# A change to a kernel

A Trainium2 kernel in Tile for eight cores. Each change is traced through the code before it is run; then its result is given, and at the end why.

## The inputs

From the reference program:

~~~python
kernel_name = 'mk_adaln_d2_jaxref_r4_e0c72a'
~~~

The reference program's inputs, by name, type and shape, before any split over the cores:

~~~text
L0_attn_x: bfloat16 [2, 2048, 256]
L0_attn_W_kv_down: bfloat16 [256, 128]
L0_attn_W_k_up: bfloat16 [128, 256]
L0_attn_W_v_up: bfloat16 [128, 256]
L0_attn_W_q: bfloat16 [256, 256]
L0_attn_W_q_rope: bfloat16 [256, 32]
L0_attn_W_k_rope: bfloat16 [128, 32]
L0_attn_W_o: bfloat16 [256, 256]
L0_ffn_gate_w: bfloat16 [256, 8]
L0_ffn_gate_b: bfloat16 [8]
L0_ffn_w1: bfloat16 [8, 256, 256]
L0_ffn_b1: bfloat16 [8, 256]
L0_ffn_w2: bfloat16 [8, 256, 256]
L0_ffn_b2: bfloat16 [8, 256]
L0_ffn_w3: bfloat16 [8, 256, 256]
L0_ffn_b3: bfloat16 [8, 256]
L0_c: bfloat16 [2, 256]
L0_wmod: bfloat16 [256, 1536]
L1_attn_W_A: bfloat16 [16, 256]
L1_attn_W_V: bfloat16 [256, 256]
L1_attn_W_O: bfloat16 [256, 256]
L1_attn_b_O: bfloat16 [256]
L1_ffn_W_r: bfloat16 [256, 256]
L1_ffn_W_k: bfloat16 [256, 256]
L1_ffn_W_v: bfloat16 [256, 256]
L1_ffn_mu_r: bfloat16 [256]
L1_ffn_mu_k: bfloat16 [256]
L1_c: bfloat16 [2, 256]
L1_wmod: bfloat16 [256, 1536]
~~~

## The kernel

This version passes the check below.

~~~python
from contextlib import ExitStack
import ml_dtypes
import numpy as np
from concourse import mybir
import concourse.bass as bass
BF = mybir.dt.bfloat16
F16 = mybir.dt.float16
F32 = mybir.dt.float32
F32R = mybir.dt.float32r
A = mybir.ActivationFunctionType
ALU = mybir.AluOpType
AX = mybir.AxisListType
G8 = [list(range(8))]
SHIFT = 16.0
ISQ = float(1.0 / np.sqrt(48.0))
EPS = 1e-5
KR = 64
NSEM = 32
NB = 8
def input_shard_spec():
    heads = (None, ("core_b", "hbm"))
    return {
        "L0_attn_x": ("core_a", None, None),
        "L0_c": ("core_a", None),
        "L1_c": ("core_a", None),
        "L0_attn_W_q": heads,
        "L0_attn_W_k_up": heads,
        "L0_attn_W_v_up": heads,
    }
def _rope_tables():
    inv = (np.float32(1.0) / np.power(np.float32(10000.0), np.arange(0, 32, 2, dtype=np.float32) / np.float32(32))).astype(np.float32)
    fr = np.outer(np.arange(2048, dtype=np.float32), inv).astype(np.float32)
    c, s = np.cos(fr).astype(np.float32), np.sin(fr).astype(np.float32)
    cc = np.concatenate([c, c], -1).reshape(16, 128, 32).transpose(1, 0, 2)
    ss = np.concatenate([-s, s], -1).reshape(16, 128, 32).transpose(1, 0, 2)
    return np.ascontiguousarray(np.stack([cc, ss], 1)).astype(np.float32)
def kernel(tc, ins, outs):
    with ExitStack() as es:
        _body(es, tc, tc.nc, ins, outs[0])
def _body(es, tc, nc, ins, out):
    ins = {k: v[tuple(slice(None) for _ in v.shape)] for k, v in ins.items()}
    V = nc.vector
    shp = es.enter_context(tc.sbuf_pool(name="shared", bufs=1))
    def sh(name, shape, dt=F32):
        return shp.tile(shape, dt, name=name)
    osend = [sh(f"osend{c}", [128, 8, 128], F16) for c in range(2)] * 2
    orv = sh("orv", [128, 4, 8, 128], F16)
    zs, zall = sh("zs", [8, 3]), sh("zall", [8, 8, 3])
    vs, vall = sh("vs", [128, 16]), sh("vall", [128, 8, 16])
    wl = [sh(f"wl{i}", [128, 8, 2, 256], BF) for i in range(3)]
    ze = sh("ze", [16, 512], BF)
    zst, zstall = sh("zst", [16, 2]), sh("zstall", [16, 8, 2])
    bds, bdr = sh("bds", [128, 8], BF), sh("bdr", [128, 8, 8], BF)
    ys = [sh(f"ys{c}", [128, 256], BF) for c in range(4)]
    fs, fall = sh("fs", [8, 1]), sh("fall", [8, 8, 1])
    redo = sh("redo", [1, 1], mybir.dt.int32)
    shared = [orv, zall, vall, zstall, bdr, fall] + wl
    cc = es.enter_context(tc.collective(replica_groups=G8, shared_outs=[t[:] for t in shared], sems=NSEM))
    es.enter_context(tc.manual_schedule())
    semi = [0]
    def a2a(dst, src):
        s = cc.sems[semi[0]]
        semi[0] += 1
        i = cc.remote_dma_broadcast_einops(dst, src, remote_sem=s, rearrange="R p S f -> S p R f")
        cc.wait_inc(s, i, acquire=[dst])
    def ag(dst, src, block=False):
        s = cc.sems[semi[0]]
        semi[0] += 1
        i = cc.remote_dma_broadcast_einops(dst, src, remote_sem=s, repeat="R p f -> S p R f")
        cc.wait_inc(s, i, acquire=[dst], block_collective=block)
    pid = nc.partition_id()
    tabs = {}
    def table(name, data):
        if name not in tabs:
            h = nc.inline_tensor(data, name=name)
            tabs[name] = h[tuple(slice(None) for _ in data.shape)]
        return tabs[name]
    X = dict(osend=osend, orv=orv, zs=zs, zall=zall, vs=vs, vall=vall, wl=wl, ze=ze, zst=zst, zstall=zstall, bds=bds, bdr=bdr, ys=ys, a2a=a2a, ag=ag, pid=pid, table=table, redo=redo)
    with ExitStack() as e1:
        _pass(e1, tc, nc, ins, out, X, False)
    flag = nc.values_load(redo[0:1, 0:1], min_val=0, max_val=1 << 20)
    with tc.If(flag > 0):
        V.memset(orv[0:8, 0, 0, 0:1], 0.0)
        for t in (wl[0], ys[0], ys[1], ys[2], ys[3]):
            V.memset(t[0:8].rearrange("p e k o -> p (e k o)")[:, 0:1] if t is wl[0] else t[0:8, 0:1], 0.0)
        V.tensor_copy(fs[:], orv[0:8, 0, 0, 0:1])
        ag(fall[:], fs[:], block=True)
        with ExitStack() as e2:
            _pass(e2, tc, nc, ins, out, X, True)
def _pass(es, tc, nc, ins, out, X, safe):
    V, S_, P_, T_ = nc.vector, nc.scalar, nc.gpsimd, nc.tensor
    osend, orv, zs, zall, vs, vall, wl, ze, zst, zstall, bds, bdr, ys, a2a, ag, pid, table = (X[k] for k in "osend orv zs zall vs vall wl ze zst zstall bds bdr ys a2a ag pid table".split())
    cp = es.enter_context(tc.sbuf_pool(name="const", bufs=1))
    up_ = es.enter_context(tc.sbuf_pool(name="upool", bufs=4))
    w1p = es.enter_context(tc.sbuf_pool(name="work1", bufs=1))
    wp = es.enter_context(tc.sbuf_pool(name="work", bufs=2))
    ees = es.enter_context(ExitStack())
    ep = ees.enter_context(tc.sbuf_pool(name="early", bufs=1))
    ewm = ees.enter_context(tc.sbuf_pool(name="ewm", bufs=1))
    ew1p = ees.enter_context(tc.sbuf_pool(name="ew1", bufs=1))
    ewp = ees.enter_context(tc.sbuf_pool(name="ework", bufs=2))
    pp = ees.enter_context(tc.sbuf_pool(name="pexp", bufs=4))
    zdp = es.enter_context(tc.tile_pool(name="zdram", bufs=1, space=bass.MemoryType.DRAM))
    ps = es.enter_context(tc.psum_pool(name="ps_s", bufs=2))
    po = es.enter_context(tc.psum_pool(name="ps_o", bufs=1))
    pw = es.enter_context(tc.psum_pool(name="ps_w", bufs=3))
    def ct(name, shape, dt=F32):
        return cp.tile(shape, dt, name=name)
    def et(name, shape, dt=F32):
        return ep.tile(shape, dt, name=name)
    def lt(name, shape, dt=F32):
        return lp_.tile(shape, dt, name=name)
    def wt(name, shape, dt=F32):
        return wp.tile(shape, dt, name=name, tag=name)
    def ew1(name, shape, dt=F32):
        return ew1p.tile(shape, dt, name=name, tag=name)
    def ewt(name, shape, dt=F32):
        return ewp.tile(shape, dt, name=name, tag=name)
    def pwt(shape, dt=F32):
        return pw.tile(shape, dt, name="w", tag="w")
    def pst(shape, dt=F32):
        return ps.tile(shape, dt, name="S", tag="S")
    mm = T_.matmul
    orecv = [orv[:, c] for c in range(4)]
    wl1f = wl[1][:].rearrange("p e k o -> p (e k o)")
    wl0f = wl[0][:].rearrange("p e k o -> p (e k o)")
    v1r = wl1f[:, 0:2048].rearrange("p (r f) -> p r f", r=8)
    cvr = wl1f[:, 2048:4096].rearrange("p (r f) -> p r f", r=8)
    zeall = wl[2][0:16].rearrange("p e k o -> p e (k o)")
    y2 = orv[:].rearrange("p c r f -> p (c r f)").bitcast(BF).rearrange("p (c r f) -> p c r f", c=2, r=8)
    yr = [wl0f[:, 2048 * c:2048 * c + 2048].rearrange("p (r f) -> p r f", r=8) for c in range(2)] + [y2[:, c] for c in range(2)]
    M = {}
    nc.scalar.preload_act_table_set("natural_log_exp_and_others")
    b4 = (pid // 4) * 4
    rr = pid % 4
    def ident(name, dt):
        h = table(name + "_tab", np.eye(128, dtype=np.float32 if dt == F32 else ml_dtypes.bfloat16))
        t = ct(name, [128, 128], dt)
        nc.scalar.dma_start(out=t[:], in_=h)
        return t
    c_sb = ct("c_sb", [4, 128], BF)
    nc.sync.dma_start(out=c_sb[0:2, :], in_=ins["L0_c"][0].rearrange("(k p) -> k p", k=2))
    nc.sync.dma_start(out=c_sb[2:4, :], in_=ins["L1_c"][0].rearrange("(k p) -> k p", k=2))
    idb = ident("idb", BF)
    xx = et("xx", [128, 16, 256], BF)
    xv = ins["L0_attn_x"][0].rearrange("(t p) d -> p t d", p=128)
    nc.sync.dma_start(out=xx[:, 0:4, :], in_=xv[:, 0:4, :])
    wm0 = ewm.tile([128, 2, 1536], BF, name="wm0", tag="wm")
    w0r = ins["L0_wmod"].rearrange("(k p) n -> p k n", k=2)
    nc.sync.dma_start(out=wm0[:, :, 0:512], in_=w0r[:, :, 0:512])
    wkd = et("wkd", [128, 2, 128], BF)
    nc.scalar.dma_start(out=wkd[:], in_=ins["L0_attn_W_kv_down"].rearrange("(k p) n -> p k n", k=2))
    up = et("up", [128, 160], BF)
    nc.scalar.dma_start(out=up[:, 0:64], in_=ins["L0_attn_W_k_up"])
    nc.scalar.dma_start(out=up[:, 64:96], in_=ins["L0_attn_W_k_rope"])
    nc.scalar.dma_start(out=up[:, 96:160], in_=ins["L0_attn_W_v_up"])
    wq = et("wq", [128, 2, 96], BF)
    nc.sync.dma_start(out=wq[:, :, 0:64], in_=ins["L0_attn_W_q"].rearrange("(k p) n -> p k n", k=2))
    nc.sync.dma_start(out=wq[:, :, 64:96], in_=ins["L0_attn_W_q_rope"].rearrange("(k p) n -> p k n", k=2))
    idf = ident("idf", F32)
    cmask = ct("cmask", [128, 128], BF)
    cm = np.where(np.arange(128)[None, :] >= np.arange(128)[:, None], 0.0, -1e30).astype(ml_dtypes.bfloat16)
    nc.sync.dma_start(out=cmask[:], in_=table("cm_tab", cm))
    rope = et("rope", [128, 2, 16, 32])
    rtab = table("rope_tab", _rope_tables())
    nc.sync.dma_start(out=rope[:, :, 0:4], in_=rtab[:, :, 0:4])
    nc.sync.dma_start(out=xx[:, 4:8, :], in_=xv[:, 4:8, :])
    nc.sync.dma_start(out=rope[:, :, 4:16], in_=rtab[:, :, 4:16])
    nc.sync.dma_start(out=xx[:, 8:12, :], in_=xv[:, 8:12, :])
    nc.sync.dma_start(out=wm0[:, :, 512:1536], in_=w0r[:, :, 512:1536])
    nc.sync.dma_start(out=xx[:, 12:16, :], in_=xv[:, 12:16, :])
    xo = ct("xo", [128, 4, 256], BF)
    nc.sync.dma_start(out=xo[:], in_=ins["L0_attn_x"][0].rearrange("(c r p) d -> p r c d", c=4, r=4)[:, bass.ds(rr, 1), :, :].rearrange("p r c d -> p (r c) d"))
    wo = ct("wo", [128, 4, 256], BF)
    V.memset(wo[:], 0.0)
    wor = ins["L0_attn_W_o"].rearrange("(g h d) n -> h d g n", g=4, h=4)
    for h in range(4):
        nc.sync.dma_start(out=wo[32 * h:32 * h + 16, :, :], in_=wor[h])
    gwb = et("gwb", [128, 2, 8], BF)
    nc.sync.dma_start(out=gwb[:], in_=ins["L0_ffn_gate_w"].rearrange("(k p) e -> p k e", k=2))
    gbb = ct("gbb", [8, 1], BF)
    nc.sync.dma_start(out=gbb[:], in_=ins["L0_ffn_gate_b"].unsqueeze(1))
    brow = et("brow", [48, 128], BF)
    for i in range(3):
        nc.sync.dma_start(out=brow[16 * i:16 * i + 16, :], in_=ins[f"L0_ffn_b{i + 1}"].rearrange("e (k p) -> (e k) p", k=2))
    for i in range(3):
        w = wl[i]
        for k in range(2):
            nc.sync.dma_start(out=w[:, :, k, :], in_=ins[f"L0_ffn_w{i + 1}"].rearrange("e (k p) o -> k p e o", k=2)[k])
    b3r = ct("b3r", [128, 2048], BF)
    nc.sync.dma_start(out=b3r[:], in_=ins["L0_ffn_b3"].rearrange("e o -> (e o)").partition_broadcast(128))
    raw = {}
    for n in ("L1_attn_W_V", "L1_attn_W_O", "L1_ffn_W_r", "L1_ffn_W_k", "L1_ffn_W_v"):
        raw[n] = et("raw_" + n, [128, 2, 256], BF)
        nc.sync.dma_start(out=raw[n][:], in_=ins[n].rearrange("(f p) n -> p f n", f=2))
    wa_raw = et("wa_raw", [16, 256], BF)
    nc.sync.dma_start(out=wa_raw[:], in_=ins["L1_attn_W_A"])
    mu_raw = et("mu_raw", [4, 128], BF)
    nc.sync.dma_start(out=mu_raw[0:2, :], in_=ins["L1_ffn_mu_r"].rearrange("(k p) -> k p", k=2))
    nc.sync.dma_start(out=mu_raw[2:4, :], in_=ins["L1_ffn_mu_k"].rearrange("(k p) -> k p", k=2))
    bor = et("bor", [128, 256], BF)
    nc.sync.dma_start(out=bor[:], in_=ins["L1_attn_b_O"].partition_broadcast(128))
    sel = ct("sel", [16, 4])
    seltab = np.zeros((8, 16, 4), np.float32)
    for i in range(8):
        for hq in range(4):
            seltab[i, 4 * (i % 4) + hq, hq] = 1.0
    nc.sync.dma_start(out=sel[:], in_=table("sel_tab", seltab.reshape(128, 4))[bass.ds(pid * 16, 16)])
    epsT = ct("epsT", [128, 1])
    V.memset(epsT[:], EPS)
    onesb = ct("onesb", [128, 128], BF)
    V.memset(onesb[:], 1.0)
    omean = ct("omean", [128, 128])
    V.memset(omean[:], 1.0 / 256.0)
    qkp = [et(f"qkp{i}", [128, 4, 2, 2, 128], F32R) for i in range(1)]
    vaug = et("vaug", [128, 16, 4, 32], F16)
    for i in range(1):
        for o in (0, 112):
            P_.memset(qkp[i][:, :, :, :, o:o + 16].bitcast(F32), 0.0)
            P_.memset(qkp[i][:, :, 1, :, o:o + 1].bitcast(F32), 1.0)
            P_.memset(qkp[i][:, :, 0, :, o:o + 1].bitcast(F32), -SHIFT * float(np.sqrt(48.0)))
    P_.memset(vaug[:, 0:4, :, 16:32], 1.0)
    P_.memset(vaug[:, 4:16, :, 16:32], 1.0)
    for c in range(2):
        P_.memset(osend[c][:], 0.0)
    QTc = {}
    KT = [et(f"KT{i}", [128, 2048], F32R) for i in range(2)]
    def rstd_of(o, var, tmp):
        S_.activation(tmp, var, A.Ln, bias=epsT[0:var.shape[0], :])
        S_.activation(o, tmp, A.Exp, scale=-0.5)
    pt = pwt([128, 4], BF)
    T_.transpose(pt[:], c_sb[:], idb[0:4, 0:4])
    cT = ct("cT", [128, 4])
    V.tensor_copy(cT[:], pt[:])
    ce = ct("ce", [128, 4])
    S_.activation(ce[:], cT[:], A.Exp, scale=-1.0)
    V.tensor_scalar(ce[:], ce[:], 1.0, None, ALU.add)
    V.reciprocal(ce[:], ce[:])
    sc_ = ct("sc_", [128, 4])
    V.tensor_tensor(sc_[:], cT[:], ce[:], ALU.mult)
    shl = ct("shl", [128, 2, 4], BF)
    V.tensor_copy(shl[:, 0, :], sc_[:])
    V.tensor_tensor(shl[:, 1, :], sc_[:], shl[:, 0, :], ALU.subtract)
    shb = et("shb", [128, 2, 4, 128], BF)
    P_.tensor_copy(shb[:], shl[:].unsqueeze(3).to_broadcast([128, 2, 4, 128]))
    def modcols(name, wm, layer, blocks):
        p = pwt([128, 16])
        for j in blocks:
            n = 0
            for k in range(2):
                for hl in range(2):
                    mm(p[:, j:j + 1], wm[:, k, 128 * j:128 * j + 128], shl[:, hl, 2 * layer + k:2 * layer + k + 1], start=(n == 0), stop=(n == 3))
                    n += 1
        t = ct(name, [128, 12])
        for j0, j1 in ((0, 4), (6, 12)):
            n = [j for j in blocks if j0 <= j < j1]
            if n:
                V.tensor_copy(t[:, n[0]:n[-1] + 1], p[:, n[0]:n[-1] + 1])
        return t
    def modrow(name, wm, layer, idx, mul=1.0):
        p = pwt([128, 256])
        n = 0
        for k in range(2):
            for hl in range(2):
                mm(p[:], shb[:, hl, 2 * layer + k, :], wm[:, k, 256 * idx:256 * idx + 256], start=(n == 0), stop=(n == 3))
                n += 1
        t = ct(name, [128, 256])
        clampg(t[:], p[:], [128, 256], mul)
        return t
    def clampg(o, g, shape, mul=1.0):
        sg, ab = ew1("cg_s", [128, 256]), ew1("cg_a", [128, 256])
        sg, ab = sg[:, :shape[1]], ab[:, :shape[1]]
        V.tensor_scalar(sg, g, 0.0, 2.0 * mul, ALU.is_ge, ALU.mult)
        V.tensor_scalar(ab, g, -1.0, 0.25, ALU.mult, ALU.max)
        V.tensor_tensor(ab, g, ab, ALU.max)
        V.scalar_tensor_tensor(o, sg, -1.0 * mul, ab, ALU.add, ALU.mult)
    ptd = pwt([128, 2, 128], BF)
    for k in range(2):
        T_.transpose(ptd[:, k, :], wkd[:, k, :], idb[:])
    wdT = et("wdT", [128, 2, 128], BF)
    S_.copy(wdT[:], ptd[:])
    wfc = w1p.tile([128, 2, 2, 256], F32, name="wfc", tag="u0")
    wf = wfc[:, 0]
    V.tensor_copy(wf[:, :, 0:96], wq[:])
    pk = pwt([128, 2, 160])
    for k in range(2):
        mm(pk[:, k, :], wdT[:, k, :], up[:], start=True, stop=True)
    S_.copy(wf[:, :, 96:256], pk[:])
    def prelude(c):
        D = {}
        ts = slice(4 * c, 4 * c + 4)
        pad = qkp[0]
        evs = [S_.copy, V.tensor_copy] if c == 0 else [V.tensor_copy] * 2
        def stats(h):
            if h == 0:
                D["st"], D["mv"] = wt("st", [128, 4, 6]), wt("mv", [128, 4, 2])
            for t in (2 * h, 2 * h + 1):
                V.bn_stats(D["st"][:, t, :], xx[:, 4 * c + t, :])
            for t in (2 * h, 2 * h + 1):
                V.bn_aggr(D["mv"][:, t, :], D["st"][:, t, :])
            if h == 1:
                tmp, D["rstd"] = wt("lnt", [128, 4]), wt("rstd", [128, 4])
                rstd_of(D["rstd"][:], D["mv"][:, :, 1], tmp[:])
        def xtr():
            pxt = pwt([128, 2, 512], BF)
            for t in range(4):
                for k in range(2):
                    T_.transpose(pxt[:, k, 128 * t:128 * t + 128], xx[:, 4 * c + t, 128 * k:128 * k + 128], idb[:])
            D["xT"] = ewt("xT", [128, 2, 512], BF)
            evs[0](D["xT"][:], pxt[:])
        def proj(t):
            if t == 0:
                D["qkv"] = ewt("qkv", [128, 4, 256])
            p = pwt([128, 256])
            n = 0
            for hl in range(2):
                for k in range(2):
                    mm(p[:], D["xT"][:, k, 128 * t:128 * t + 128], whl[:, hl, k, :], start=(n == 0), stop=(n == 3))
                    n += 1
            V.scalar_tensor_tensor(D["qkv"][:, t, :], p[:], D["rstd"][:, t:t + 1], c0[:], ALU.mult, ALU.add)
        def place(eng, qs):
            qkv = D["qkv"]
            nq, q_0 = len(qs), min(qs)
            qk = qkv[:, :, 0:192].rearrange("p t (q f) -> p t q f", q=2)[:, :, q_0:q_0 + nq]
            t1, t2 = ew1(f"t1{q_0}", [128, 4, nq, 32]), ew1(f"t2{q_0}", [128, 4, nq, 32])
            rb = [rope[:, i, ts, :].unsqueeze(2).to_broadcast([128, 4, nq, 32]) for i in range(2)]
            eng.tensor_tensor(t1[:], qk[:, :, :, 64:96], rb[0], ALU.mult)
            eng.tensor_tensor(t2[:, :, :, 0:16], qk[:, :, :, 80:96], rb[1][:, :, :, 0:16], ALU.mult)
            eng.tensor_tensor(t2[:, :, :, 16:32], qk[:, :, :, 64:80], rb[1][:, :, :, 16:32], ALU.mult)
            for q in qs:
                qi = q - q_0
                src = qkv[:, :, 96 * q:96 * q + 64].rearrange("p t (a h d) -> p t a h d", a=2, h=2)
                for a in range(2):
                    eng.tensor_tensor(pad[:, :, q, a, 32:96].rearrange("p t (h d) -> p t h d", h=2), t1[:, :, qi, :].unsqueeze(2).to_broadcast([128, 4, 2, 32]), t2[:, :, qi, :].unsqueeze(2).to_broadcast([128, 4, 2, 32]), ALU.add)
                for h in range(2):
                    eng.tensor_copy(pad[:, :, q, :, 16 + 80 * h:32 + 80 * h], src[:, :, :, h])
        def vput():
            P_.tensor_copy(vaug[:, ts, :, 0:16], D["qkv"][:, :, 192:256].rearrange("p t (h d) -> p t h d", h=4))
        def tr(q, pr):
            if q == 0 and pr == 0:
                QTc[c] = [ewt(f"QT{i}", [128, 512], F32R) for i in range(2)]
            p = pwt([128, 4, 128])
            for t in range(4):
                mm(p[:, t, :], pad[:, t, q, pr, :], idr[:], start=True, stop=True)
            dst = KT[pr][:, 512 * c:512 * c + 512] if q else QTc[c][pr][:]
            evs[(pr + q) % 2](dst, p[:].rearrange("p a b -> p (a b)"))
        def rowmax():
            for t in range(4):
                T = 4 * c + t
                for pr in range(2):
                    for h in range(2):
                        nks = T // 4 + 1
                        mxs = ew1("mxs", [128, 8])
                        for kc in range(nks):
                            w = min(512, 128 * (T + 1) - 512 * kc)
                            p = pwt([128, 512])
                            last = kc == nks - 1
                            mm(p[:, 0:w], QTc[c][pr][64 * h:64 * h + KR, 128 * t:128 * t + 128], KT[pr][64 * h:64 * h + KR, 512 * kc:512 * kc + w], start=True, stop=not last)
                            if last:
                                mm(p[:, w - 128:w], cmask[:], idb[:], start=False, stop=True)
                            V.tensor_reduce(mxs[:, kc:kc + 1], p[:, 0:w], AX.X, ALU.max)
                        mx = ew1("mx", [128, 1])
                        V.tensor_reduce(mx[:], mxs[:, 0:nks], AX.X, ALU.max)
                        o = 112 * h
                        V.tensor_scalar(pad[:, t, 0, pr, o:o + 1], mx[:], -1.0, -SHIFT * float(np.sqrt(48.0)), ALU.mult, ALU.add)
            for pr in range(2):
                tr(0, pr)
            for o in (0, 112):
                V.memset(pad[:, :, 0, :, o:o + 1].bitcast(F32), -SHIFT * float(np.sqrt(48.0)))
        if c == 0:
            def rest():
                place(P_, [1])
                place(V, [0])
            def rest2():
                for pr in range(2):
                    for q in (0, 1):
                        tr(q, pr)
                vput()
                if safe:
                    rowmax()
            M["pl0"] = rest, rest2
            return [lambda: stats(0), lambda: stats(1), xtr] + [lambda t=t: proj(t) for t in range(4)] + [rest]
        return [lambda: stats(0), lambda: stats(1), xtr] + [lambda t=t: proj(t) for t in range(4)] + [lambda: (place(P_, [1]), place(V, [0]), vput()), lambda: None, lambda: None, lambda: tr(1, 0), lambda: tr(1, 1), lambda: tr(0, 0), lambda: (tr(0, 1), rowmax() if safe else None)]
    pl0 = prelude(0)
    for f in pl0[:3]:
        f()
    m0a = modcols("m0a", wm0, 0, [0, 1, 2, 3])
    ca1 = ct("ca1", [128, 2])
    V.tensor_scalar(ca1[:], m0a[:, 2:4], 1.0, None, ALU.add)
    idr = ct("idr", [128, 128], F32R)
    wc = wfc[:, 1]
    for k in range(2):
        V.tensor_scalar(wc[:, k, :], wf[:, k, :], ca1[:, k:k + 1], None, ALU.mult)
    pm = pwt([128, 256])
    for k in range(2):
        mm(pm[:], omean[:], wc[:, k, :], start=(k == 0), stop=(k == 1))
    sab = et("sab", [128, 2, 128])
    P_.tensor_copy(sab[:], m0a[:, 0:2].unsqueeze(2).to_broadcast([128, 2, 128]))
    pc = pwt([128, 256])
    for k in range(2):
        mm(pc[:], sab[:, k, :], wf[:, k, :], start=(k == 0), stop=(k == 1))
    c0 = et("c0", [128, 256])
    S_.copy(c0[:], pc[:])
    V.tensor_tensor(wc[:], wc[:], pm[:].unsqueeze(1).to_broadcast([128, 2, 256]), ALU.subtract)
    whl = et("whl", [128, 2, 2, 256], BF)
    V.tensor_copy(whl[:, 0], wc[:])
    V.tensor_tensor(whl[:, 1], wc[:], whl[:, 0], ALU.subtract)
    V.tensor_copy(idr[:], idf[:])
    x1 = ct("x1", [128, 4, 256])
    h2T = ct("h2T", [128, 2, 512], BF)
    lgT = ct("lgT", [8, 512])
    def layernorm_stats(xin, tag):
        st, mv = wt("st1" + tag, [128, 6]), wt("mv1" + tag, [128, 2])
        tmp, rstd = wt("lnt1" + tag, [128, 1]), wt("rstd1" + tag, [128, 1])
        V.bn_stats(st[:], xin)
        V.bn_aggr(mv[:], st[:])
        rstd_of(rstd[:], mv[:, 1:2], tmp[:])
        return mv, rstd
    def post(c):
        D = {}
        def a0():
            D["p"] = p = pwt([128, 256])
            for R in range(2):
                mm(p[:], orecv[c][:, bass.ds(b4 + R, 1), :].rearrange("p o t -> p (o t)"), wo[:, R, :], start=(R == 0), stop=False)
        def a():
            p = D["p"]
            for R in range(2, 4):
                mm(p[:], orecv[c][:, bass.ds(b4 + R, 1), :].rearrange("p o t -> p (o t)"), wo[:, R, :], start=False, stop=(R == 3))
            t = wt("xt", [128, 256])
            V.tensor_tensor(t[:], p[:], M["ga0"][:], ALU.mult)
            V.tensor_tensor(x1[:, c, :], t[:], xo[:, c, :], ALU.add)
            D["mv"], D["rstd"] = layernorm_stats(x1[:, c, :], "")
        def b():
            D["hn"] = wt("hn", [128, 256])
            V.tensor_scalar(D["hn"][:], x1[:, c, :], D["mv"][:, 0:1], D["rstd"][:], ALU.subtract, ALU.mult)
        def d():
            ph = pwt([128, 2, 128])
            for k in range(2):
                T_.transpose(ph[:, k, :], D["hn"][:, 128 * k:128 * k + 128], idf[:])
            D["hT"] = wt("hT", [128, 2, 128])
            V.tensor_copy(D["hT"][:], ph[:])
            for k in range(2):
                P_.tensor_scalar(h2T[:, k, 128 * c:128 * c + 128], D["hT"][:, k, :], M["cb1"][:, k:k + 1], M["m0b"][:, 6 + k:7 + k], ALU.mult, ALU.add)
        def e():
            pl = pwt([8, 128])
            for k in range(2):
                mm(pl[:], M["gw"][:, k, :], D["hT"][:, k, :], start=(k == 0), stop=(k == 1))
            V.tensor_scalar(lgT[:, 128 * c:128 * c + 128], pl[:], M["lb"][:], None, ALU.add)
        return [a0, a, b, d, e]
    def setup0():
        M["m0b"] = m0b = modcols("m0b", wm0, 0, [6, 7, 8, 9, 10, 11])
        M["cb1"] = cb1 = ct("cb1", [128, 2])
        V.tensor_scalar(cb1[:], m0b[:, 8:10], 1.0, None, ALU.add)
    def setup0b():
        m0b = M["m0b"]
        M["gb0"] = gb0 = ct("gb0", [128, 2])
        clampg(gb0[:], m0b[:, 10:12], [128, 2])
    def setup1():
        gwf = et("gwf", [128, 2, 8])
        V.tensor_copy(gwf[:], gwb[:])
        M["gw"] = gw = ct("gw", [128, 2, 8])
        for k in range(2):
            V.tensor_scalar(gw[:, k, :], gwf[:, k, :], M["cb1"][:, k:k + 1], None, ALU.mult)
        plb = pwt([8, 1])
        for k in range(2):
            mm(plb[:], gwf[:, k, :], M["m0b"][:, 6 + k:7 + k], start=(k == 0), stop=(k == 1))
        M["lb"] = lb = ct("lb", [8, 1])
        V.tensor_tensor(lb[:], plb[:], gbb[:], ALU.add)
        M["wm1"] = ewm.tile([128, 2, 1536], BF, name="wm1", tag="wm")
        nc.sync.dma_start(out=M["wm1"][:], in_=ins["L1_wmod"].rearrange("(k p) n -> p k n", k=2))
    def bias_setup():
        pb = pwt([128, 48], BF)
        T_.transpose(pb[:], brow[:], idb[0:48, 0:48])
        M["bT"] = ct("bT", [128, 48])
        V.tensor_copy(M["bT"][:], pb[:])
        V.tensor_scalar(b3r[:], b3r[:], -1.0, None, ALU.mult)
    u3 = ct("u3", [128, 4, 8, 256], BF)
    def mlp(c0, n):
        D = {}
        na = [0]
        npt = [0]
        w = 128 * n
        def bank(shape):
            npt[0] += 1
            return pst(shape) if M["acts"] and npt[0] % 3 == 0 else pwt(shape)
        def lay(li, e):
            D[li, e] = u = up_.tile([128, 2, w], BF, name=f"u{li}", tag=f"u{li}")
            p = bank([128, 2, w])
            for ob in range(2):
                for k in range(2):
                    rhs = D[0, e][:, k, :] if li else h2T[:, k, 128 * c0:128 * c0 + w]
                    mm(p[:, ob, :], wl[li][:, e, k, 128 * ob:128 * ob + 128], rhs, start=(k == 0), stop=(k == 1))
            for ob in range(2):
                b = M["bT"][:, 16 * li + 2 * e + ob:16 * li + 2 * e + ob + 1]
                na[0] += 1
                if na[0] % 4 < M["acts"]:
                    S_.activation(u[:, ob, :], p[:, ob, :], A.Relu, bias=b)
                else:
                    V.tensor_scalar(u[:, ob, :], p[:, ob, :], b, 0.0, ALU.add, ALU.max)
        def lay3(e):
            if n == 2:
                p = bank([128, 2, 256])
                for c in range(2):
                    for k in range(2):
                        mm(p[:, c, :], D[1, e][:, k, 128 * c:128 * c + 128], wl[2][:, e, k, :], start=(k == 0), stop=(k == 1))
                V.tensor_tensor(u3[:, c0:c0 + 2, e, :], p[:], b3r[:, 256 * e:256 * e + 256].unsqueeze(1).to_broadcast([128, 2, 256]), ALU.max)
            elif e % 2:
                p = bank([128, 2, 256])
                for i in range(2):
                    for k in range(2):
                        mm(p[:, i, :], D[1, e - 1 + i][:, k, :], wl[2][:, e - 1 + i, k, :], start=(k == 0), stop=(k == 1))
                V.tensor_tensor(u3[:, c0, e - 1:e + 1, :], p[:], b3r[:, 256 * e - 256:256 * e + 256].rearrange("p (a b) -> p a b", a=2), ALU.max)
        L = []
        for t in range(12):
            if t < 8:
                L.append(lambda t=t: lay(0, t))
            if 2 <= t < 10:
                L.append(lambda t=t: lay(1, t - 2))
            if 4 <= t:
                L.append(lambda t=t: lay3(t - 4))
        return L
    def wtrans(n):
        p = pwt([128, 2, 2, 128], BF)
        for f in range(2):
            for k in range(2):
                T_.transpose(p[:, k, f, :], raw[n][:, f, 128 * k:128 * k + 128], idb[:])
        return p[:].rearrange("p k f n -> p k (f n)")
    def l1setup():
        def a():
            M["m1"] = m1 = modcols("m1", M["wm1"], 1, [0, 1, 2, 3, 6, 7, 8, 9])
            M["m1p"] = m1p = ct("m1p", [128, 12])
            V.tensor_scalar(m1p[:, 2:4], m1[:, 2:4], 1.0, None, ALU.add)
            V.tensor_scalar(m1p[:, 8:10], m1[:, 8:10], 1.0, None, ALU.add)
        def b():
            M["ga1"] = modrow("ga1", M["wm1"], 1, 2)
        def d():
            M["gb1"] = modrow("gb1", M["wm1"], 1, 5, 0.5)
        def e():
            pmu = pwt([128, 4], BF)
            T_.transpose(pmu[:], mu_raw[:], idb[0:4, 0:4])
            M["mu"], M["omu"] = ct("mu", [128, 4]), ct("omu", [128, 4])
            V.tensor_copy(M["mu"][:], pmu[:])
            V.tensor_scalar(M["omu"][:], M["mu"][:], -1.0, 1.0, ALU.mult, ALU.add)
            pwa = pwt([128, 2, 16], BF)
            for k in range(2):
                T_.transpose(pwa[:, k, :], wa_raw[:, 128 * k:128 * k + 128], idb[0:16, 0:16])
            M["waT"] = ct("waT", [128, 2, 16], BF)
            V.tensor_copy(M["waT"][:], pwa[:])
        def f():
            M["wvT"] = ct("wvT", [128, 2, 256], BF)
            S_.copy(M["wvT"][:], wtrans("L1_attn_W_V"))
        def g(n, src, row):
            M[n] = ct(n, [128, 2, 256], BF)
            V.tensor_tensor(M[n][:], wtrans(src), M[row][:].unsqueeze(1).to_broadcast([128, 2, 256]), ALU.mult)
            if row == "ga1":
                M["gbo"] = ct("gbo", [128, 256])
                P_.tensor_tensor(M["gbo"][:], M["ga1"][:], bor[:], ALU.mult)
        def h(i, n):
            a, b = ct(f"rk{i}a", [128, 2, 256], BF), ct(f"rk{i}b", [128, 2, 256], BF)
            p = wtrans(n)
            for k in range(2):
                V.tensor_scalar(a[:, k, :], p[:, k, :], M["mu"][:, 2 * i + k:2 * i + k + 1], None, ALU.mult)
                S_.activation(b[:, k, :], p[:, k, :], A.Copy, scale=M["omu"][:, 2 * i + k:2 * i + k + 1])
            M[f"rk{i}"] = (a, b)
        return [a, b, d, e, f, lambda: g("woT", "L1_attn_W_O", "ga1"), lambda: g("wcT", "L1_ffn_W_v", "gb1"), lambda: h(0, "L1_ffn_W_r"), lambda: h(1, "L1_ffn_W_k")]
    steps = [(c, kt) for c in range(4) for kt in range(4 * c + 4)]
    live = {}
    Oc = {}
    def q0of(c, kt):
        return max(0, (kt - 4 * c) * 128)
    def scores(i, pr):
        c, kt = steps[i]
        q0 = q0of(c, kt)
        S = pst([128, 2, 512])
        for h in range(2):
            mm(S[:, h, q0:], KT[pr][64 * h:64 * h + KR, 128 * kt:128 * kt + 128], QTc[c][pr][64 * h:64 * h + KR, q0:512], start=True, stop=(kt < 4 * c))
        if kt >= 4 * c:
            for h in range(2):
                mm(S[:, h, q0:q0 + 128], idb[:], cmask[:], start=False, stop=True)
        P = pp.tile([128, 2, 512], BF, name="P", tag="P")
        S_.activation(P[:, :, q0:], S[:, :, q0:], A.Exp, scale=ISQ)
        live[i, pr] = P
    def pv(i):
        c, kt = steps[i]
        q0 = q0of(c, kt)
        if kt == 0:
            Oc[c] = po.tile([128, 512], F32, name="O", tag="O")
        for h in range(4):
            mm(Oc[c][32 * h:32 * h + 32, q0:], vaug[:, kt, h, :], live[i, h // 2][:, h % 2, q0:], start=(kt == 0), stop=(kt == 4 * c + 3))
        del live[i, 0], live[i, 1]
    rng = ct("rng", [128, 4, 2])
    def normalize(c):
        oT = ew1("oT", [128, 16, 32])
        V.transpose(oT[:].rearrange("p a b -> p (a b)"), Oc[c][:])
        rc = wt("rc", [128, 16])
        V.reciprocal(rc[:], oT[:, :, 16])
        V.tensor_reduce(rng[:, c, 0:1], oT[:, :, 16], AX.X, ALU.min)
        V.tensor_reduce(rng[:, c, 1:2], oT[:, :, 16], AX.X, ALU.max)
        on = ew1("on", [128, 16, 32], F16)
        V.tensor_tensor(on[:], oT[:], rc[:].unsqueeze(2).to_broadcast([128, 16, 32]), ALU.mult)
        V.transpose(osend[c][:, bass.ds(b4, 4), :].rearrange("p a b -> p (a b)"), on[:].rearrange("p a b -> p (a b)"))
        a2a(orecv[c], osend[c][:])
    pl1, pl2, pl3 = prelude(1), prelude(2), prelude(3)
    setups = [lambda: M.update(ga0=modrow("ga0", wm0, 0, 2)), setup0, setup0b, setup1, bias_setup]
    p0, p1, p2, p3 = post(0), post(1), post(2), post(3)
    def mix(*qs):
        out, qs = [], [list(q) for q in qs]
        n = max(len(q) for q in qs)
        for t in range(n):
            for q in qs:
                k0, k1 = len(q) * t // n, len(q) * (t + 1) // n
                out += q[k0:k1]
        return out
    ls = l1setup()
    m01 = mlp(0, 2)
    M["acts"] = 0
    bg = {
        0: pl1[10:] + pl2[:3],
        1: pl2[3:8] + pl3[:3] + setups[:1] + pl2[10:],
        2: mix(pl3[3:8] + pl3[10:], setups[1:]) + mix(p0, ls[:3]),
        3: mix(p1, ls[3:]) + mix(p2, m01[:NB]),
    }
    pl0[-1:] = []
    pl0r, pl0t = M["pl0"]
    for f in pl0[3:]:
        f()
    pl0r()
    for f in pl1[:7]:
        f()
    pl0t()
    pl1[7]()
    scores(0, 0)
    scores(0, 1)
    done = 0.0
    for i, (c, kt) in enumerate(steps):
        n = 4 * c + 4
        if kt == 0:
            q, left, acc = bg[c], len(bg[c]), 0.0
            tot = sum(512 - q0of(c, k) for k in range(n))
        last = kt == n - 1
        def pump(frac):
            while q and (left - len(q)) < (acc + frac * (512 - q0of(c, kt))) / tot * left:
                q.pop(0)()
        if last:
            while q:
                q.pop(0)()
        if i + 1 < len(steps):
            scores(i + 1, 0)
            pump(0.5)
            scores(i + 1, 1)
        pv(i)
        if last:
            normalize(c)
        pump(1.0)
        acc += 512 - q0of(c, kt)
    def run(L):
        for f in L:
            f()
    ees.close()
    lp_ = es.enter_context(tc.sbuf_pool(name="late", bufs=1))
    lw = es.enter_context(tc.sbuf_pool(name="lwork", bufs=2))
    def lw2(name, shape, dt=F32):
        return lw.tile(shape, dt, name=name, tag=name)
    v1s = lt("v1s", [128, 8, 256], BF)
    cvs = lt("cvs", [128, 8, 256], BF)
    P_.memset(v1s[:], 0.0)
    P_.memset(cvs[:], 0.0)
    m01 = m01[NB:]
    M["acts"] = 3
    m2 = mlp(2, 1)
    m3 = mlp(3, 1)
    run(m01)
    run(p3[:2])
    run(m2[:4])
    run(p3[2:3])
    run(m2[4:8])
    run(p3[3:4])
    run(m2[8:12])
    run(p3[4:])
    okm, okn = ct("okm", [128, 4, 2]), ct("okn", [128, 1])
    V.tensor_scalar(okm[:, :, 0], rng[:, :, 0], 1e-30, None, ALU.is_ge)
    V.tensor_scalar(okm[:, :, 1], rng[:, :, 1], 1e30, None, ALU.is_le)
    V.tensor_reduce(okn[:], okm[:].rearrange("p a b -> p (a b)"), AX.X, ALU.add)
    okb = ct("okb", [128, 1], BF)
    V.tensor_scalar(okb[:], okn[:], -1.0, 8.0, ALU.mult, ALU.add)
    pbad = pwt([8, 1])
    mm(pbad[:], onesb[:, 0:8], okb[:], start=True, stop=True)
    M["bad"] = ct("bad", [8, 1])
    V.tensor_copy(M["bad"][:], pbad[:])
    ng = ct("ng", [8, 1])
    V.tensor_reduce(zs[:, 0:1], lgT[:], AX.X, ALU.max)
    V.tensor_scalar(ng[:], zs[:, 0:1], -1.0, None, ALU.mult)
    ejunk = lt("ejunk", [8, 512])
    S_.activation(ejunk[:], lgT[:], A.Exp, bias=ng[:], accum_out=zs[:, 1:2])
    V.tensor_copy(zs[:, 2:3], M["bad"][:])
    ag(zall[:], zs[:])
    run(m2[12:] + m3[:3])
    zown = ct("zown", [8, 4, 2])
    V.tensor_copy(zown[:], zall[:, bass.ds(b4, 4), 0:2])
    if not safe:
        nbad = ct("nbad", [8, 1])
        V.tensor_reduce(nbad[:], zall[:, :, 2], AX.X, ALU.add)
        V.tensor_copy(X["redo"][:], nbad[0:1, :])
    zm, zd = ct("zm", [8, 1]), ct("zd", [8, 4])
    V.tensor_reduce(zm[:], zown[:, :, 0], AX.X, ALU.max)
    V.tensor_scalar(zd[:], zown[:, :, 0], zm[:], None, ALU.subtract)
    S_.activation(zd[:], zd[:], A.Exp)
    run(m3[3:5])
    V.tensor_tensor(zd[:], zd[:], zown[:, :, 1], ALU.mult)
    zz = ct("zz", [8, 1])
    V.tensor_reduce(zz[:], zd[:], AX.X, ALU.add)
    S_.activation(zz[:], zz[:], A.Ln)
    run(m3[5:7])
    V.tensor_tensor(zz[:], zz[:], zm[:], ALU.add)
    lp = lt("lp", [8, 512])
    V.tensor_scalar(lp[:], lgT[:], zz[:], None, ALU.subtract)
    run(m3[7:9])
    plt = pwt([128, 4, 8])
    for c in range(4):
        T_.transpose(plt[:, c, :], lp[:, 128 * c:128 * c + 128], idf[0:8, 0:8])
    lk = ct("lk", [128, 4, 8])
    V.tensor_copy(lk[:], plt[:])
    mx8 = ct("mx8", [128, 4, 8])
    for c in range(4):
        V.max(mx8[:, c, :], lk[:, c, :])
    ind = ct("ind", [128, 4, 8], BF)
    V.tensor_tensor(ind[:], lk[:], mx8[:, :, 1:2].to_broadcast([128, 4, 8]), ALU.is_ge)
    wtk = ct("wtk", [128, 4, 8])
    S_.activation(wtk[:], lk[:], A.Exp)
    run(m3[9:11])
    wgt = ct("wgt", [128, 4, 8], BF)
    V.tensor_tensor(wgt[:], wtk[:], ind[:], ALU.mult)
    run(m3[11:13])
    pit = pwt([8, 4, 128], BF)
    for c in range(4):
        T_.transpose(pit[:, c, :], ind[:, c, :], idb[:])
    indT = ct("indT", [8, 4, 128], BF)
    V.tensor_copy(indT[:], pit[:])
    pws = pwt([128, 8])
    for c in range(4):
        mm(pws[:], onesb[:], wgt[:, c, :], start=(c == 0), stop=(c == 3))
    wsum = ct("wsum", [128, 8])
    V.tensor_copy(wsum[:], pws[:])
    wb = ct("wb", [128, 8, 2])
    V.tensor_tensor(wb[:], M["bT"][:, 32:48].rearrange("p (e k) -> p e k", e=8), wsum[:].unsqueeze(2).to_broadcast([128, 8, 2]), ALU.mult)
    pv_ = po.tile([128, 2, 8, 2], F32, name="O", tag="O")
    def vmm(h, e, cs):
        for ob in range(2):
            for c in cs:
                mm(pv_[:, h, e, ob:ob + 1], u3[:, c, e, 128 * ob:128 * ob + 128], wgt[:, c, e:e + 1], start=(c == cs[0]), stop=(c == cs[-1]))
    rest = m3[13:]
    for i in range(max(len(rest), 8)):
        if i < len(rest):
            rest[i]()
        if i < 8:
            vmm(0, i, (0, 1, 2))
    V.tensor_tensor(wb[:], pv_[:, 0], wb[:], ALU.add)
    for e in range(8):
        vmm(1, e, (3,))
    V.tensor_tensor(vs[:].rearrange("p (e k) -> p e k", e=8), pv_[:, 1], wb[:], ALU.add)
    ag(vall[:], vs[:])
    vt = ct("vt", [128, 16])
    V.tensor_reduce(vt[:], vall[:].rearrange("p r f -> p f r"), AX.X, ALU.add)
    vg = ct("vg", [128, 2, 8])
    V.tensor_tensor(vg[:].rearrange("p k e -> p e k"), vt[:].rearrange("p (e k) -> p e k", e=8), M["gb0"][:].unsqueeze(1).to_broadcast([128, 8, 2]), ALU.mult)
    pv8 = pwt([8, 2, 128])
    for k in range(2):
        T_.transpose(pv8[:, k, :], vg[:, k, :], idf[:])
    vhl = ct("vhl", [8, 2, 256], BF)
    pv8f = pv8[:].rearrange("p a b -> p (a b)")
    S_.copy(vhl[:, 0, :], pv8f)
    V.tensor_tensor(vhl[:, 1, :], pv8f, vhl[:, 0, :], ALU.subtract)
    x2 = lt("x2", [128, 4, 256])
    x2b = lt("x2b", [128, 4, 256])
    x3 = x2b
    h3T = lt("h3T", [128, 2, 512], BF)
    h3R = lt("h3R", [128, 2, 512], BF)
    h4T = lt("h4T", [128, 2, 4, 129], BF)
    ident_act = A.Identity
    def lnT(xin, nm, outs_):
        st, mv = lt(nm + "st", [128, 4, 6]), lt(nm + "mv", [128, 4, 2])
        tmp, rstd, nmr = lt(nm + "tmp", [128, 4]), lt(nm + "rs", [128, 4]), lt(nm + "nm", [128, 4])
        hn = lt(nm + "hn", [128, 4, 256], BF)
        for c in range(4):
            V.bn_stats(st[:, c, :], xin[:, c, :])
            V.bn_aggr(mv[:, c, :], st[:, c, :])
        rstd_of(rstd[:], mv[:, :, 1], tmp[:])
        V.scalar_tensor_tensor(nmr[:], mv[:, :, 0], -1.0, rstd[:], ALU.mult, ALU.mult)
        for c in range(4):
            if c % 2 == 0:
                V.tensor_scalar(hn[:, c, :], xin[:, c, :], mv[:, c, 0:1], rstd[:, c:c + 1], ALU.subtract, ALU.mult)
            else:
                S_.activation(hn[:, c, :], xin[:, c, :], ident_act, scale=rstd[:, c:c + 1], bias=nmr[:, c:c + 1])
        p = [pwt([128, 512], BF) for _ in range(2)]
        for k in range(2):
            for c in range(4):
                T_.transpose(p[k][:, 128 * c:128 * c + 128], hn[:, c, 128 * k:128 * k + 128], idb[:])
        outs_(p)
    px = [pwt([128, 2, 256]) for _ in range(2)]
    for h in range(2):
        for i in range(2):
            for hl in range(2):
                mm(px[h][:, i, :], indT[:, 2 * h + i, :], vhl[:, hl, :], start=(hl == 0), stop=(hl == 1))
        V.tensor_tensor(x2[:, 2 * h:2 * h + 2, :], px[h][:], x1[:, 2 * h:2 * h + 2, :], ALU.add)
    def ev3(p):
        V.tensor_scalar(h3T[:, 0, :], p[0][:], M["m1p"][:, 2:3], M["m1"][:, 0:1], ALU.mult, ALU.add)
        S_.activation(h3T[:, 1, :], p[1][:], ident_act, scale=M["m1p"][:, 3:4], bias=M["m1"][:, 1:2])
        for k in range(2):
            V.tensor_copy(h3R[:, k, :].rearrange("p (g s) -> p g s", s=32), h3T[:, k, :].rearrange("p (g s) -> p g s", s=32)[:, :, ::-1])
    lnT(x2, "l3", ev3)
    P_.tensor_tensor(x2b[:], x2[:], M["gbo"][:].unsqueeze(1).to_broadcast([128, 4, 256]), ALU.add)
    pz = pwt([16, 512])
    for k in range(2):
        mm(pz[:], M["waT"][:, k, :], h3T[:, k, :], start=(k == 0), stop=(k == 1))
    V.tensor_reduce(zst[:, 0:1], pz[:], AX.X, ALU.max)
    nz = ct("nz", [16, 1])
    V.tensor_scalar(nz[:], zst[:, 0:1], -0.25, None, ALU.mult)
    S_.activation(ze[:], pz[:], A.Exp, scale=0.25, bias=nz[:], accum_out=zst[:, 1:2])
    ag(zstall[:], zst[:])
    ag(zeall, ze[:])
    for half in range(2):
        p = pst([128, 4, 2, 4, 16])
        for c in range(2):
            for u in range(4):
                t0 = 128 * (2 * half + c) + 32 * u
                for k in range(2):
                    for hq in range(4):
                        mm(p[32 * hq:32 * hq + 32, :, c, u, :], h3R[:, k, t0:t0 + 32], M["wvT"][:, k, :].rearrange("p (o h d) -> p h o d", o=4, h=4)[:, hq], start=(k == 0), stop=(k == 1))
        (S_.copy if half else V.tensor_copy)(v1s[:, bass.ds(b4, 4), 128 * half:128 * half + 128], p[:].rearrange("p o c u d -> p o (c u d)"))
    a2a(v1r, v1s[:])
    zo = ct("zo", [16, 4, 2])
    V.tensor_copy(zo[:], zstall[:, bass.ds(b4, 4), :])
    zmm, zdd = ct("zmm", [16, 1]), ct("zdd", [16, 4])
    V.tensor_reduce(zmm[:], zo[:, :, 0], AX.X, ALU.max)
    V.tensor_scalar(zdd[:], zo[:, :, 0], zmm[:], None, ALU.subtract)
    S_.activation(zdd[:], zdd[:], A.Exp, scale=0.25)
    zt, zq = ct("zt", [16, 4]), ct("zq", [16, 1])
    V.tensor_tensor(zt[:], zdd[:], zo[:, :, 1], ALU.mult)
    V.tensor_reduce(zq[:], zt[:], AX.X, ALU.add)
    V.reciprocal(zq[:], zq[:])
    zf = ct("zf", [16, 4])
    V.tensor_scalar(zf[:], zdd[:], zq[:], None, ALU.mult)
    sels = lt("sels", [16, 4, 4], BF)
    V.tensor_tensor(sels[:], sel[:].unsqueeze(1).to_broadcast([16, 4, 4]), zf[:].unsqueeze(2).to_broadcast([16, 4, 4]), ALU.mult)
    zp = lt("zp", [4, 128 + 2048], BF)
    P_.memset(zp[:, 0:128], 0.0)
    for R in range(4):
        p = pwt([4, 4, 128])
        mm(p[:].rearrange("p a b -> p (a b)"), sels[:, R, :], zeall[:, bass.ds(b4 + R, 1), :].rearrange("p o t -> p (o t)"), start=True, stop=True)
        dst = zp[:, 128:].rearrange("p (c r f) -> p r c f", c=4, r=4)[:, R]
        (S_.copy if R % 2 else V.tensor_copy)(dst, p[:])
    v1 = lt("v1", [128, 16, 4, 16], BF)
    V.tensor_copy(v1[:].rearrange("p (c r) u d -> p r c (u d)", r=4), v1r[:, bass.ds(b4, 4), :].rearrange("p r (c f) -> p r c f", c=4))
    ztp = lt("ztp", [128, 2144], BF)
    zdr = zdp.tile([4, 2176], BF, name="zdr")
    nc.sync.dma_start(out=zdr[:], in_=zp[:])
    for hq in range(4):
        row = zdr[hq:hq + 1, 1:1 + 2144]
        src = bass.AP(row.tensor, row.offset, [[1, 32], [1, 2144]])
        (nc.sync, nc.scalar)[hq % 2].dma_start(out=ztp[32 * hq:32 * hq + 32, :], in_=src)
    cv = [pst([128, 2, 512]) for _ in range(2)]
    for dl in range(16):
        for u in range(4):
            na = 16 - dl
            w0 = 128 * dl - 32 * u + 96
            for hq in range(4):
                mm(cv[hq // 2][:, hq % 2, 16 * dl:256], ztp[32 * hq:32 * hq + 32, w0:w0 + 128], v1[32 * hq:32 * hq + 32, 0:na, u, :], start=(dl == 0 and u == 0), stop=(dl == 15 and u == 3))
    for hq in range(4):
        src = cv[hq // 2][:, hq % 2, 0:256].rearrange("p (c r d) -> p r c d", c=4, r=4)
        dst = cvs[:, bass.ds(b4, 4), :].rearrange("p r (c h d) -> p h r c d", c=4, h=4)[:, hq]
        (S_.copy if hq % 2 else V.tensor_copy)(dst, src)
    a2a(cvr, cvs[:])
    at = lt("at", [128, 4, 256], BF)
    V.tensor_copy(at[:].rearrange("p c (r f) -> p r c f", r=4), cvr[:, bass.ds(b4, 4), :].rearrange("p r (c f) -> p r c f", c=4))
    pa = [pwt([128, 512], BF) for _ in range(2)]
    aT = lt("aT", [128, 2, 512], BF)
    for k in range(2):
        for c in range(4):
            T_.transpose(pa[k][:, 128 * c:128 * c + 128], at[:, c, 128 * k:128 * k + 128], idb[:])
        (S_.copy if k else V.tensor_copy)(aT[:, k, :], pa[k][:])
    for h in range(2):
        p2_ = pwt([128, 2, 256])
        for i in range(2):
            for k in range(2):
                mm(p2_[:, i, :], aT[:, k, 128 * (2 * h + i):128 * (2 * h + i) + 128], M["woT"][:, k, :], start=(k == 0), stop=(k == 1))
        V.tensor_tensor(x3[:, 2 * h:2 * h + 2, :], p2_[:], x2b[:, 2 * h:2 * h + 2, :], ALU.add)
    def ev4(p):
        V.tensor_scalar(h4T[:, 0, :, 1:129], p[0][:].rearrange("p (c f) -> p c f", c=4), M["m1p"][:, 8:9], M["m1"][:, 6:7], ALU.mult, ALU.add)
        S_.activation(h4T[:, 1, :, 1:129], p[1][:].rearrange("p (c f) -> p c f", c=4), ident_act, scale=M["m1p"][:, 9:10], bias=M["m1"][:, 7:8])
    lnT(x3, "l4", ev4)
    nc.scalar.preload_act_table_set("exp_and_others")
    V.tensor_copy(bds[:].rearrange("p (k c) -> p k c", k=2), h4T[:, :, :, 128])
    ag(bdr[:], bds[:])
    pk_ = [pwt([128, 4, 128]) for _ in range(2)]
    pr_ = [pst([128, 2, 256]) for _ in range(2)]
    def kpart(i):
        for ob in range(2):
            for k in range(2):
                mm(pk_[ob][:], M["rk1"][i][:, k, 128 * ob:128 * ob + 128], h4T[:, k, :, 1 - i:129 - i], start=(i == 0 and k == 0), stop=(i == 1 and k == 1))
    def rgrp(c):
        n = 0
        for i in range(2):
            for k in range(2):
                mm(pr_[c // 2][:, c % 2, :], h4T[:, k, c, 1 - i:129 - i], M["rk0"][i][:, k, :], start=(n == 0), stop=(n == 3))
                n += 1
    kpart(0)
    lin = lt("lin", [128, 2, 20], BF)
    P_.memset(lin[:], 0.0)
    V.tensor_copy(lin[:, :, 1:17].rearrange("p k (c r) -> p r k c", r=4), bdr[:, bass.ds(b4, 4), :].rearrange("p r (k c) -> p r k c", k=2))
    V.tensor_copy(h4T[:, :, :, 0], lin[:, :, bass.ds(rr, 16)].rearrange("p k (c r) -> p k c r", r=4)[:, :, :, 0])
    kpart(1)
    ka = lt("ka", [128, 2, 512], BF)
    for ob in range(2):
        kr = lw2("kr", [128, 512])
        V.tensor_scalar(kr[:], pk_[ob][:].rearrange("p a b -> p (a b)"), 0.0, None, ALU.max)
        S_.activation(ka[:, ob, :], kr[:], A.Square)
    th = lt("th", [128, 2, 512])
    for h in range(2):
        rgrp(2 * h)
        rgrp(2 * h + 1)
        S_.activation(th[:, h, :], pr_[h][:].rearrange("p a b -> p (a b)"), A.Tanh, scale=0.5)
    ov = out.rearrange("b (c r p) d -> c p b r d", c=4, r=4)
    for c in range(4):
        p2_ = pwt([128, 256])
        for k in range(2):
            mm(p2_[:], ka[:, k, 128 * c:128 * c + 128], M["wcT"][:, k, :], start=(k == 0), stop=(k == 1))
        t = lw2("yt", [128, 256])
        V.scalar_tensor_tensor(t[:], th[:, c // 2, 256 * (c % 2):256 * (c % 2) + 256], 1.0, p2_[:], ALU.add, ALU.mult)
        V.tensor_tensor(ys[c][:], t[:], x3[:, c, :], ALU.add)
        ag(yr[c], ys[c][:])
        for b in range(2):
            nc.sync.dma_start(out=ov[c][:, b], in_=yr[c][:, 4 * b:4 * b + 4, :])
~~~

## The check

Each version is built for the chip and then run in the instruction-level simulator with its race detector on. The run must end, and the outputs must be finite and agree with the reference within bounds. A version can fail by a data race, a semaphore race, a deadlock, NaN or inf, wrong values, a read of memory that it has not written, or a refusal by the build. The simulator fills memory that was never written with NaN and refuses most reads of bytes that still belong to an earlier tile. Tile gives a tile its slot at its first write; tiles of one tag take their slots in the order in which the code first writes them, while other ready work may be reordered; a deadlock over slots is found when the kernel is built.

## Change 1, to the kernel above

~~~diff
--- before.py
+++ after.py
@@ -11,7 +11,7 @@
 ALU = mybir.AluOpType
 AX = mybir.AxisListType
 G8 = [list(range(8))]
-SHIFT = 16.0
+SHIFT = 75.0
 ISQ = float(1.0 / np.sqrt(48.0))
 EPS = 1e-5
 KR = 64
@@ -80,9 +80,10 @@
         _pass(e1, tc, nc, ins, out, X, False)
     flag = nc.values_load(redo[0:1, 0:1], min_val=0, max_val=1 << 20)
     with tc.If(flag > 0):
-        V.memset(orv[0:8, 0, 0, 0:1], 0.0)
-        for t in (wl[0], ys[0], ys[1], ys[2], ys[3]):
-            V.memset(t[0:8].rearrange("p e k o -> p (e k o)")[:, 0:1] if t is wl[0] else t[0:8, 0:1], 0.0)
+        V.memset(orv[0:8, :, :, 0:1], 0.0)
+        V.memset(wl[0][0:8, :, :, 0:1], 0.0)
+        for t in ys:
+            V.memset(t[0:8, 0:1], 0.0)
         V.tensor_copy(fs[:], orv[0:8, 0, 0, 0:1])
         ag(fall[:], fs[:], block=True)
         with ExitStack() as e2:
@@ -593,7 +594,8 @@
         oT = ew1("oT", [128, 16, 32])
         V.transpose(oT[:].rearrange("p a b -> p (a b)"), Oc[c][:])
         rc = wt("rc", [128, 16])
-        V.reciprocal(rc[:], oT[:, :, 16])
+        V.tensor_scalar(rc[:], oT[:, :, 16], 1e-30, None, ALU.max)
+        V.reciprocal(rc[:], rc[:])
         V.tensor_reduce(rng[:, c, 0:1], oT[:, :, 16], AX.X, ALU.min)
         V.tensor_reduce(rng[:, c, 1:2], oT[:, :, 16], AX.X, ALU.max)
         on = ew1("on", [128, 16, 32], F16)
~~~

### Trace

1. The diff by hunk.
- `SHIFT` goes from 16 to 75. It feeds the memsets of `qkp` columns 0 and 112 and the constant in `rowmax`.
- The redo block now memsets `orv[0:8, :, :, 0:1]` and `wl[0][0:8, :, :, 0:1]`, and loops over `ys`.
- `normalize` writes `rc` as max(sum, 1e-30), then takes the reciprocal in place.

2. First pass with SHIFT 75. The query pad column holds -75*sqrt(48) = -519.6 and the key column holds 1. `S_.activation(P..., A.Exp, scale=ISQ)` therefore gives exp(s - 75), about 2.8e-33 at s = 0. A normal bf16 reaches down to about 1.2e-38, so ordinary scores survive. Row sums stay finite in fp32.

3. Does the range test still hold? `okm` needs every sum to be at least 1e-30, hence a sum of exp(s) near 373. Query 0 has one unmasked key, so it would need s near 5.9 on every head. That is implausible. `rng` reads `oT`, not the clamped `rc`, so the clamp does not hide this. `okb` becomes positive and `nbad` is above 0. Its bound is 8*128*8 = 8192, inside `max_val`. All cores sum the same `zall`, so all take the branch. The redo path now runs.

4. Is the first pass harmful meanwhile? The clamped `rc` is at most 1e30. A sum of 2.8e-33 gives attention scaled by 0.0028, small and finite in F16. Routing and the later layers stay finite. This output is provisional.

5. Does the clamp spoil the safe pass as well? If its largest term were e^-75, the floor would dominate. `rowmax` takes `mx` from QT·KT, where QT already contains the pad: mx = rawmax - 519.6. It writes `mx * -1.0 + (-519.6)` = -rawmax + 519.6 - 519.6 = -rawmax. The new Q pad is -rawmax, so P = exp((raw - rawmax)/sqrt(48)). The largest term is about 1 and sums lie between about 1 and 2048. The 1e-30 floor does nothing there, and the suspicion of wrong values closes.

6. Pad lifetime in `rowmax`. For c = 0, `rest2` runs `tr`, `vput`, `rowmax` before `pl1[7]` places chunk 1. For c = 1, `rowmax` is popped in bg[0], and place(2) comes in bg[1]. For c = 3, `pl3[3:8]` precedes `pl3[10:]`. The columns are set back to -519.6 before the next chunk. The diagonal adds cmask transposed, which is [q,k] as required.

7. QT slots in the safe pass: tags QT0 and QT1 have two slots and two tiles per chunk. Chunk 1's second tile needs a slot while scores(2,1) and scores(3,*) still read chunk 0's second. Can this block? Those scores need only PE and the exps. A slot cycle would be found at build, and this body with these allocations was built already; the diff changes none of them.

8. Handover memsets. `yr[2]` and `yr[3]` alias all of `orv`: 4096 fp16 columns, two 2048-column halves. The new write touches every 128-column block, so it meets both output-DMA reads of each half. `wl[0]` is touched in all 16 blocks of 256, covering `yr[0]` and `yr[1]`. The loop covers all four send sources. These six VectorE writes precede the `fs` copy on the same engine, and `ag(fall..., block=True)` follows. Peers' second-pass writes thus come after local reads. The zeroed weight columns are reloaded by the second pass's `wl` DMAs before `mlp`.

9. Semaphores: one pass uses 4 + 4 + 2 + 1 + 4 = 15. Two passes and `fall` make 31, within `NSEM` = 32, and each is used once. The first-pass waits cannot be met by second-pass increments.

10. Operand legality. The memsets are SBUF writes with at most three free dimensions starting at partition 0. The added `tensor_scalar` reads fp32 `oT` and writes fp32 `rc`. The in-place `reciprocal` is a same-engine read after write, for which the Trainium skill's VectorE page asks for a semaphore; Tile tracks that dependence.

11. Weighing. The redo body now executes, and its cross-core handover is the riskiest access; the full-block memsets before `ag(fall[:], fs[:], block=True)` order it. The cancellation in `rowmax` restores correct sums. Residual risk lies in runtime ordering inside the redo body. The forecast is a pass.

Verdict before the run: it passes the check (chance of passing: 62 in 100).

### Result

The version passed the check.

## Why change 1 passed

A near version failed with a data race:

~~~text
concourse.bass_interp.WorkerRaceCondition: Worker process crashed during simulation: 2 (exit code 1), 3 (exit code 1), 6 (exit code 1), 7 (exit code 1)
Worker 2 raised bass_rust.RaceCondition: Multi-core race on orv_99: prior op issued by core 1, current op issued by core 5 (detected on core 1)
WRITE(orv_99) without proper synchronization with prior op READ(orv_99) that updates DMAHW1_88 to 128, but this WRITE only waited on DMAHW1_88 >= 112. The prior op is SDMA packets on HWDGE queue of SP (qSPDynamicHW) engines 0,1,2,3,4,5,6,7,8,9,10,11,12,13,14,15 (#49 on engine 0).
[cut]
~~~

From that version to this one:

~~~diff
--- before.py
+++ after.py
@@ -81,7 +81,8 @@
     flag = nc.values_load(redo[0:1, 0:1], min_val=0, max_val=1 << 20)
     with tc.If(flag > 0):
-        V.memset(orv[0:8, 0, 0, 0:1], 0.0)
-        for t in (wl[0], ys[0], ys[1], ys[2], ys[3]):
-            V.memset(t[0:8].rearrange("p e k o -> p (e k o)")[:, 0:1] if t is wl[0] else t[0:8, 0:1], 0.0)
+        V.memset(orv[0:8, :, :, 0:1], 0.0)
+        V.memset(wl[0][0:8, :, :, 0:1], 0.0)
+        for t in ys:
+            V.memset(t[0:8, 0:1], 0.0)
         V.tensor_copy(fs[:], orv[0:8, 0, 0, 0:1])
         ag(fall[:], fs[:], block=True)
~~~

The change makes the guarded second pass likely run: `SHIFT = 75.0` puts a query-0 sum near e^-75, below the `1e-30` test, so `redo` becomes positive. The weak place is then the handover. The first pass ends with eight output DMAs reading `yr[c][:, 4 * b:4 * b + 4, :]`, and `yr` aliases `wl[0]` and `orv`. The second pass has peers push into `orv` again. A core may only announce `fs` once its own reads are done.

The near version cleared one column of `orv` and one column of `wl[0]`, each on eight partitions. Each lies in the range of a single output DMA (c=2, b=0 and c=0, b=0), so the other reads had no overlapping write to wait for them. Its message fits: core 5's write to core 1's `orv` waited for `DMAHW1_88 >= 112`, while an SP read brought it to 128, one DMA of 16 more. Which DMA is not named; the only SP reads of `orv` are the four output DMAs of c=2 and c=3, and the memset waited for the one at c=2, b=0, so it is one of the other three.

Here `orv[0:8, :, :, 0:1]` touches all 32 blocks and `wl[0][0:8, :, :, 0:1]` all 16, so every read overlaps a memset. The `fs` copy follows on VectorE, and `ag(fall[:], fs[:], block=True)` is a Pool wait that holds later sends. The rule that an overlapping write waits comes from Tile's dependency tracking. The old lines also stand in the passing kernel, where at shift 16 the arm was likely not taken.

On a chip. No chip run of this version is shown, and a pass in the simulator leaves that open.

The trace in hindsight. The forecast was right. Step 8 decided it: both halves of `orv` and all of `wl[0]` are touched before `fs` is sent, which is what the near run lacked. Step 2 is false in "about 2.8e-33 at s = 0": e^-75 is about 2.7e-33. Step 4 repeats it in "attention scaled by 0.0028"; the value is about 0.0027. Neither changes the conclusion. The semaphore count in step 9 stands: 15 + 15 + 1 = 31 of 32. Step 7 closed partly on the body having been built already; the pass settles that no slot cycle arises. The near version's race supports step 3, that the arm runs, though no line prints the flag.

To carry over. When a change makes a guarded second pass run that reuses buffers peers push into, check that the handover write overlaps the range of each outstanding DMA read, not just one element of the buffer.
